# A change to a kernel

A Trainium2 kernel in Tile for eight cores. Each change is traced through the code before it is run; then its result is given, and at the end why.

## The inputs

From the reference program:

~~~python
kernel_name = 'mk_recurrent_d1_jaxref_r8_e9e358'
_drawn_inputs = setup_float32
def setup_float32(seed: int=0):
    np.random.seed(seed)
    _w = jnp.asarray
    def _L0_attn_setup():
        import jax, jax.numpy as jnp
        import numpy as np
        D_MODEL = 128
        NUM_HEADS = 16
        HEAD_DIM = D_MODEL // NUM_HEADS
        WINDOW = 128
        SCALE = HEAD_DIM ** (-0.5)
        key = jax.random.key(0)
        ks = jax.random.split(key, 5)
        B, S = (2, 256)
        x = jax.random.normal(ks[0], (B, S, D_MODEL), dtype=jnp.float32)
        init = lambda k: jax.random.normal(k, (D_MODEL, D_MODEL), dtype=jnp.float32) * D_MODEL ** (-0.5)
        return {'x': x, 'Wq': init(ks[1]), 'Wk': init(ks[2]), 'Wv': init(ks[3]), 'Wo': init(ks[4])}
    _L0_attn_in = _L0_attn_setup()
    def _L0_ffn_setup():
        import jax, jax.numpy as jnp
        import numpy as np
        E, D, F = (8, 128, 512)
        B, S = (4, 256)
        def _layernorm(x, g, b, eps=1e-05):
            mu = jnp.mean(x, axis=-1, keepdims=True)
            var = jnp.var(x, axis=-1, keepdims=True)
            return (x - mu) * jax.lax.rsqrt(var + eps) * g + b
        key = jax.random.key(0)
        ks = jax.random.split(key, 5)
        return {'input_features': jax.random.normal(ks[0], (B, S, D), jnp.float32), 'centroids': jax.random.normal(ks[1], (E, D), jnp.float32) * 0.1, 'ln_g': jnp.ones((E, D), jnp.float32), 'ln_b': jnp.zeros((E, D), jnp.float32), 'w1': jax.random.normal(ks[2], (E, F, D), jnp.float32) * (1.0 / np.sqrt(D).astype(np.float32)), 'b1': jnp.zeros((E, F), jnp.float32), 'w2': jax.random.normal(ks[3], (E, D, F), jnp.float32) * (1.0 / np.sqrt(F).astype(np.float32)), 'b2': jnp.zeros((E, D), jnp.float32)}
    _L0_ffn_in = _L0_ffn_setup()
    _d = {'L0_attn_x': _L0_attn_in['x'], 'L0_attn_Wq': _L0_attn_in['Wq'], 'L0_attn_Wk': _L0_attn_in['Wk'], 'L0_attn_Wv': _L0_attn_in['Wv'], 'L0_attn_Wo': _L0_attn_in['Wo'], 'L0_ffn_centroids': _L0_ffn_in['centroids'], 'L0_ffn_ln_g': _L0_ffn_in['ln_g'], 'L0_ffn_ln_b': _L0_ffn_in['ln_b'], 'L0_ffn_w1': _L0_ffn_in['w1'], 'L0_ffn_b1': _L0_ffn_in['b1'], 'L0_ffn_w2': _L0_ffn_in['w2'], 'L0_ffn_b2': _L0_ffn_in['b2']}
    _x0 = _d['L0_attn_x']
    _d['L0_attn_x'] = jax.random.normal(jax.random.fold_in(jax.random.key(0), 1), (4, 512, 128), dtype=_x0.dtype)
    del _x0
    return _d
def setup_float32(seed=0):
    import zlib
    import numpy as np
    out = dict(_drawn_inputs(seed))
    spreads = {'L0_ffn_ln_g': (1.0, 0.6),
     'L0_ffn_ln_b': (0.0, 0.8),
     'L0_ffn_b1': (0.0, 0.8),
     'L0_ffn_b2': (0.0, 0.8)}
    factors = {}
    for name, (base, spread) in spreads.items():
        noise = np.random.default_rng([zlib.crc32(name.encode()), seed]).standard_normal(out[name].shape)
        drawn = base * np.exp(spread * noise) if base else spread * noise
        out[name] = jnp.asarray(drawn.astype(out[name].dtype))
    for name, factor in factors.items():
        out[name] = (out[name] * factor).astype(out[name].dtype)
    return out
def setup_inputs():
    return {k: jnp.asarray(v).astype(jnp.bfloat16) for k, v in setup_float32(0).items()}
~~~

## The kernel

This version passes the check below.

~~~python
import numpy as np
import ml_dtypes
import concourse.bass as bass
from concourse import mybir
from concourse.libnrt import PhysicalAddress, logical_to_physical_core_id
from concourse.replica_groups import get_dma_mask_from_physical
from concourse.kernels.custom_comms.mesh import tile_mesh_allgather_device
BF = mybir.dt.bfloat16
F32 = mybir.dt.float32
U32 = mybir.dt.uint32
I32 = mybir.dt.int32
ALU = mybir.AluOpType
ACTF = mybir.ActivationFunctionType
AX = mybir.AxisListType
EPS = 1e-5
SCALE = 8.0 ** -0.5
BIG = 1e30
CAP = 64
SAFE = 64.0
GROUPS = [list(range(8))]
def input_shard_spec():
    all8 = ("core_a", "core_b", "hbm")
    return {
        "L0_attn_x": (("core_a", "core_b"), None, None),
        "L0_ffn_ln_g": (all8, None),
        "L0_ffn_ln_b": (all8, None),
        "L0_ffn_w1": (all8, None, None),
        "L0_ffn_b1": (all8, None),
        "L0_ffn_w2": (all8, None, None),
    }
def kernel(tc, ins, outs):
    nc = tc.nc
    x = ins["L0_attn_x"]
    out = outs[0]
    eye = np.eye(128, dtype=np.float32)
    k_np = np.zeros((128, 476), np.float32)
    k_np[:, 0:128] = eye
    k_np[:, 128:256] = eye[::-1]
    for p in range(128):
        k_np[p, 256 + (p // 8) % 4] = 1.0
    k_np[:, 260:268] = np.arange(8)
    k_np[:, 268:284] = np.tile(256 * np.arange(8), 2)
    k_np[:, 332:460] = np.triu(np.ones((128, 128)))
    for p in range(128):
        k_np[p, 460 + p // 8] = 1.0
    s_np = np.broadcast_to((256 * np.arange(8)[:, None] + np.arange(1, CAP + 1)[None, :]).reshape(1, 512), (128, 512))
    c_s = nc.inline_tensor(np.ascontiguousarray(s_np).astype(np.float16), name="c_slots")
    c_k = nc.inline_tensor(k_np.astype(ml_dtypes.bfloat16), name="c_const")
    nc.scalar.preload_act_table_set("natural_log_exp_and_others")
    with (
        tc.tile_pool(name="sb", bufs=1) as sb,
        tc.tile_pool(name="wp", bufs=10) as wkp,
        tc.tile_pool(name="wh", bufs=4) as wkh,
        tc.psum_pool(name="ps", bufs=1) as ps,
    ):
        def pair(tag, shape, dt, name):
            return ps.tile(shape, dt, name=name, tag=tag)
        def bank(tag, shape, dt, name):
            return ps.tile(shape, dt, name=name, tag=tag)
        x4 = sb.tile([128, 4, 128], BF, name="x4")
        nc.sync.dma_start(out=x4[:], in_=x[0].rearrange("(k p) d -> p k d", p=128))
        cid = sb.tile([128, 476], BF, name="cid")
        nc.scalar.dma_start(out=cid[:], in_=c_k[:, :])
        ident = cid[:, 0:128]
        base = cid[:, 268:284]
        tri = cid[:, 332:460]
        heads = cid[:, 460:476]
        w1n = sb.tile([128, 4, 128], BF, name="w1n")
        nc.sync.dma_start(out=w1n[:].rearrange("p c d -> p (c d)"), in_=ins["L0_ffn_w1"][0].rearrange("(p c) d -> p (c d)", c=4))
        wnat = sb.tile([128, 4, 128], BF, name="wnat")
        nc.scalar.dma_start(out=wnat[:, 0, :], in_=ins["L0_attn_Wq"][:, :])
        w2n = sb.tile([128, 512], BF, name="w2n")
        nc.sync.dma_start(out=w2n[:], in_=ins["L0_ffn_w2"][0])
        nc.scalar.dma_start(out=wnat[:, 1, :], in_=ins["L0_attn_Wk"][:, :])
        nc.scalar.dma_start(out=wnat[:, 2, :], in_=ins["L0_attn_Wv"][:, :])
        nc.sync.dma_start(out=wnat[:, 3, :], in_=ins["L0_attn_Wo"][:, :])
        keys = sb.tile([128, 512], mybir.dt.float16, name="keys")
        nc.sync.dma_start(out=keys[:], in_=c_s[:, :])
        gb = sb.tile([128, 2], BF, name="gb")
        nc.gpsimd.dma_start(out=gb[:, 0:1], in_=ins["L0_ffn_ln_g"][0].rearrange("(p o) -> p o", o=1))
        nc.gpsimd.dma_start(out=gb[:, 1:2], in_=ins["L0_ffn_ln_b"][0].rearrange("(p o) -> p o", o=1))
        b1r = sb.tile([1, 512], BF, name="b1r")
        nc.gpsimd.dma_start(out=b1r[:], in_=ins["L0_ffn_b1"][:, :])
        cent = sb.tile([8, 128], BF, name="cent")
        nc.gpsimd.dma_start(out=cent[:], in_=ins["L0_ffn_centroids"][:, :])
        b2n = sb.tile([8, 128], BF, name="b2n")
        nc.gpsimd.dma_start(out=b2n[:], in_=ins["L0_ffn_b2"][:, :])
        E = mybir.EngineType
        order = tc.manual_schedule(engines={E.PE, E.Activation, E.DVE, E.Pool})
        order.__enter__()
        zeros = sb.tile([128, 512], BF, name="zeros")
        nc.vector.memset(zeros[:], 0.0)
        warm = bank("y", [128, 512], F32, "warm")
        for i in range(7):
            nc.tensor.matmul(warm[:], lhsT=zeros[:, 0:128], rhs=zeros[:], start=True, stop=True, skip_group_check=True)
        vh = nc.vector.partition_id() % 2
        sh = nc.sync.partition_id() % 2
        xe = sb.tile([128, 256], BF, name="xe")
        nc.sync.dma_start(out=xe[0:64, :], in_=x[0][bass.ds(sh * 384, 128), :].rearrange("(p t) d -> p (t d)", t=2))
        nc.sync.dma_start(out=xe[64:128, :], in_=x[0][bass.ds(sh * 128 + 128, 128), :].rearrange("(p t) d -> p (t d)", t=2))
        ones = sb.tile([128, 128], BF, name="ones")
        nc.vector.memset(ones[:], 1.0)
        on128 = sb.tile([1, 128], BF, name="on128")
        nc.vector.memset(on128[:], 1.0 / 128.0)
        vaug = sb.tile([128, 3, 16, 9], BF, name="vaug")
        nc.vector.memset(vaug[:, :, :, 8:9], 1.0)
        every = sb.tile([128, 7, 256], BF, name="every")
        nc.vector.memset(every[:], 0.0)
        xa = x4[:, bass.ds(vh * 3, 1), :].rearrange("p o d -> p (o d)")
        xb_ = x4[:, bass.ds(vh + 1, 1), :].rearrange("p o d -> p (o d)")
        xc = x4[:, bass.ds(2 - vh, 1), :].rearrange("p o d -> p (o d)")
        xs = [xa, xb_, xc]
        st = sb.tile([128, 3, 6], F32, name="st")
        mv = sb.tile([128, 3, 2], F32, name="mv")
        vv = sb.tile([128, 5], F32, name="vv")
        rr = sb.tile([128, 5], F32, name="rr")
        for b in range(2):
            nc.vector.bn_stats(st[:, b, :], xs[b])
        for b in range(2):
            nc.vector.bn_aggr(mv[:, b, :], st[:, b, :])
        nc.vector.tensor_scalar_add(vv[:, 0:2], mv[:, 0:2, 1], EPS)
        nc.vector.tensor_scalar(out=vv[:, 2:4], in0=mv[:, 0:2, 1], scalar1=1.0 + EPS, scalar2=EPS + EPS * EPS, op0=ALU.mult, op1=ALU.add)
        nc.scalar.activation(rr[:, 0:4], vv[:, 0:4], ACTF.Ln)
        nc.scalar.activation(rr[:, 0:4], rr[:, 0:4], ACTF.Exp, scale=-0.5)
        nc.vector.bn_stats(st[:, 2, :], xs[2])
        ij = sb.tile([128, 128], BF, name="ij")
        nc.vector.tensor_copy(ij[:], cid[:, bass.ds(vh * 128, 128)])
        nc.vector.bn_aggr(mv[:, 2, :], st[:, 2, :])
        nc.vector.tensor_scalar_add(vv[:, 4:5], mv[:, 2, 1:2], EPS)
        nc.scalar.activation(rr[:, 4:5], vv[:, 4:5], ACTF.Ln)
        nc.scalar.activation(rr[:, 4:5], rr[:, 4:5], ACTF.Exp, scale=-0.5)
        nc.scalar.preload_act_table_set("exp_and_others")
        cf = sb.tile([128, 12], F32, name="cf")
        wps = pair("a", [128, 2048], BF, "wps")
        for c in range(4):
            nc.tensor.transpose(wps[:, c * 128:(c + 1) * 128], w1n[:, c, :], ident)
        aps = pair("b", [128, 2048], BF, "aps")
        for i in range(2):
            nc.tensor.transpose(aps[:, i * 128:(i + 1) * 128], wnat[:, i, :], ident)
        wt = sb.tile([128, 3, 128], BF, name="wt")
        z = sb.tile([128, 3, 128], BF, name="z")
        zr = sb.tile([128, 384], BF, name="zr")
        zps = pair("c", [128, 2048], BF, "zps")
        def normal(b):
            nc.vector.tensor_scalar(out=z[:, b, :], in0=xs[b], scalar1=mv[:, b, 0:1], scalar2=rr[:, 2 * b:2 * b + 1] if b == 2 else rr[:, b:b + 1], op0=ALU.subtract, op1=ALU.mult)
            nc.tensor.transpose(zps[:, b * 128:(b + 1) * 128], z[:, b, :], ij[:])
        normal(0)
        normal(1)
        nc.vector.tensor_copy(wt[:, 0:2, :].rearrange("p a b -> p (a b)"), aps[:, 0:256])
        nc.vector.tensor_copy(zr[:, 0:256], zps[:, 0:256])
        normal(2)
        w2v = w2n[:].rearrange("d (p c) -> d c p", c=4)
        for c in range(4):
            nc.tensor.transpose(aps[:, 1024 + c * 128:1152 + c * 128], w2v[:, c, :], ident)
        nc.vector.tensor_copy(cf[:], cid[:, 256:268])
        w1t = sb.tile([128, 512], BF, name="w1t")
        gbf = sb.tile([128, 2], F32, name="gbf")
        nc.gpsimd.tensor_copy(gbf[:], gb[:])
        gn = sb.tile([128, 1], F32, name="gn")
        nc.gpsimd.tensor_scalar(out=gn[:], in0=gbf[:, 1:2], scalar1=gbf[:, 0:1], scalar2=1.0 / 128.0, op0=ALU.subtract, op1=ALU.mult)
        fold = sb.tile([128, 128], BF, name="fold")
        nc.gpsimd.tensor_scalar(out=fold[:], in0=ident, scalar1=gbf[:, 0:1], scalar2=gn[:], op0=ALU.mult, op1=ALU.add)
        cz = sb.tile([128, 128], BF, name="cz")
        nc.gpsimd.memset(cz[:], 0.0)
        mneg = sb.tile([128, 256], BF, name="mneg")
        nc.gpsimd.affine_select(out=mneg[:, 128:256], in_=cz[:], pattern=[[1, 128]], base=0, channel_multiplier=-1, compare_op=ALU.is_ge, fill=-BIG)
        mone = sb.tile([128, 256], BF, name="mone")
        nc.gpsimd.affine_select(out=mneg[:, 0:128], in_=cz[:], pattern=[[-1, 128]], base=0, channel_multiplier=1, compare_op=ALU.is_ge, fill=-BIG)
        wsend1 = sb.tile([128, 512], BF, name="wsend1")
        wsend2 = sb.tile([128, 512], BF, name="wsend2")
        qps = bank("o", [128, 512], F32, "qps")
        kps = bank("y", [128, 512], F32, "kps")
        nc.tensor.matmul(kps[:, 0:256], lhsT=wt[:, 1, :], rhs=zr[:, 0:256], start=True, stop=True)
        nc.tensor.matmul(qps[:, 0:256], lhsT=wt[:, 0, :], rhs=zr[:, 0:256], start=True, stop=True)
        kT = sb.tile([128, 384], BF, name="kT")
        qb = sb.tile([128, 256], BF, name="qb")
        qm = sb.tile([128, 4, 256], BF, name="qm")
        nc.scalar.copy(kT[:, 0:256], kps[:, 0:256])
        nc.vector.tensor_copy(zr[:, 256:384], zps[:, 256:384])
        nc.vector.tensor_copy(w1t[:], wps[:, 0:512])
        nc.tensor.matmul(kps[:, 256:384], lhsT=wt[:, 1, :], rhs=zr[:, 256:384], start=True, stop=True)
        nc.vector.tensor_copy(qb[:], qps[:, 0:256])
        nc.scalar.copy(kT[:, 256:384], kps[:, 256:384])
        wf = pair("a", [128, 1024], F32, "wf")
        nc.tensor.matmul(wf[:, 0:512], lhsT=fold[:], rhs=w1t[:], start=True, stop=False)
        nc.tensor.matmul(wf[:, 0:512].rearrange("d (c p) -> d c p", c=4), lhsT=on128[:], rhs=b1r[:].rearrange("o (p c) -> o c p", c=4), start=False, stop=True)
        nc.scalar.copy(wsend1[:], wf[:, 0:512])
        nc.scalar.copy(wsend2[:], aps[:, 1024:1536])
        def qmask(m):
            nc.vector.tensor_scalar(out=qm[:, m, :], in0=qb[:], scalar1=cf[:, m:m + 1], scalar2=None, op0=ALU.mult)
        qmask(0)
        sqk = sb.tile([128, 384], BF, name="sqk")
        def squares_k():
            nc.gpsimd.tensor_tensor(out=sqk[:], in0=kT[:], in1=kT[:], op=ALU.mult)
        wall1 = sb.tile([128, 8, 512], BF, name="wall1")
        wall2 = sb.tile([128, 8, 512], BF, name="wall2")
        coll = tc.collective(replica_groups=GROUPS, shared_outs=[wall1[:], wall2[:]], sems=2)
        cw = coll.__enter__()
        i1 = cw.remote_dma_broadcast_einops(wall1[:], wsend1[:], remote_sem=cw.sems[0], repeat="R p f -> S p R f")
        squares_k()
        i2 = cw.remote_dma_broadcast_einops(wall2[:], wsend2[:], remote_sem=cw.sems[1], repeat="R p f -> S p R f")
        cw.wait_inc(cw.sems[0], i1, acquire=[wall1[:]])
        cw.wait_inc(cw.sems[1], i2, acquire=[wall2[:]])
        coll.__exit__(None, None, None)
        for b in range(2):
            nc.tensor.transpose(aps[:, 512 + b * 128:640 + b * 128], z[:, b, :], ident)
        nc.tensor.transpose(aps[:, 768:776], cent[:], ident[0:8, 0:8])
        for i in range(2, 4):
            nc.tensor.transpose(aps[:, i * 128:(i + 1) * 128], wnat[:, i, :], ident)
        zn = sb.tile([128, 256], BF, name="zn")
        nc.vector.tensor_copy(zn[:], aps[:, 512:768])
        centT = sb.tile([128, 8], BF, name="centT")
        nc.vector.tensor_copy(centT[:], aps[:, 768:776])
        wot = sb.tile([128, 128], BF, name="wot")
        rat = sb.tile([128, 2], F32, name="rat")
        opened = []
        def pv(P, gi, c0, kb, qb, h):
            nc.tensor.matmul(ops[:, qb * 144 + h * 9:qb * 144 + h * 9 + 9], lhsT=P[:, gi, c0:c0 + 128], rhs=vaug[:, kb, h, :],
                             start=not opened, stop=False, skip_group_check=True)
            opened.append(1)
        def keep_ge(ap, sign, n):
            nc.gpsimd.affine_select(out=ap, in_=ap, pattern=[[0, n], [-sign, 128]], base=0, channel_multiplier=sign,
                                    compare_op=ALU.is_ge, fill=0.0)
        def less_max(S, gi, c0, qb, h, nm):
            nc.tensor.matmul(S[:, gi, c0:c0 + 128], lhsT=nm[:, qb, h:h + 1].to_broadcast([128, 128]), rhs=ident, start=False, stop=True, skip_group_check=True)
        class Unit:
            def __init__(self, kind, gp, m=None, pe_mask=False):
                self.kind, self.gp, self.m, self.pe_mask = kind, gp, m, pe_mask
                self.heads = (lambda gi, mm: 4 * (2 * gp + gi) + mm)
            def mm(self, tag, nm=None):
                S = self.S = pair(tag, [128, 2, 512], F32, "S")
                gp, m = self.gp, self.m
                one = self.pe_mask
                kw = dict(stop=(nm is None), skip_group_check=True)
                if self.kind == "ab":
                    for kb in range(2):
                        for gi in range(2):
                            r = slice(32 * (2 * gp + gi), 32 * (2 * gp + gi) + 32)
                            nc.tensor.matmul(S[:, gi, kb * 256:kb * 256 + 256], lhsT=kT[r, kb * 128:kb * 128 + 128], rhs=qm[r, m, :], start=(kb == 0 or not one), **kw)
                            for qb_ in range(2 if nm is not None else 0):
                                less_max(S, gi, kb * 256 + qb_ * 128, qb_, self.heads(gi, m), nm)
                    if one:
                        for gi in range(2):
                            nc.tensor.matmul(S[:, gi, 128:384], lhsT=ident, rhs=mneg[:], start=False, stop=True, skip_group_check=True)
                else:
                    for m in range(4):
                        for gi in range(2):
                            r = slice(32 * (2 * gp + gi), 32 * (2 * gp + gi) + 32)
                            nc.tensor.matmul(S[:, gi, m * 128:m * 128 + 128], lhsT=kT[r, 256:384], rhs=qm[r, m, 128:256], start=(m == 0 or not one), **kw)
                            if nm is not None:
                                less_max(S, gi, m * 128, 1, self.heads(gi, m), nm)
                    if one:
                        for gi in range(2):
                            nc.tensor.matmul(S[:, gi, :].rearrange("p (m q) -> p m q", m=4), lhsT=ident, rhs=mneg[:, 128:256].unsqueeze(1).to_broadcast([128, 4, 128]), start=False, stop=True, skip_group_check=True)
            def exp(self):
                self.P = wkp.tile([128, 2, 512], BF, name="P")
                nc.scalar.activation(self.P[:], self.S[:], ACTF.Exp, scale=SCALE)
            def mask(self, dve=False):
                P = self.P
                if self.pe_mask:
                    return
                if dve:
                    nc.vector.tensor_tensor(out=P[:, :, 128:384], in0=P[:, :, 128:384], in1=mone[:].unsqueeze(1).to_broadcast([128, 2, 256]), op=ALU.mult)
                    return
                if self.kind == "ab":
                    keep_ge(P[:, :, 128:256], 1, 2)
                    keep_ge(P[:, :, 256:384], -1, 2)
                else:
                    keep_ge(P[:].rearrange("p g (m q) -> p (g m) q", m=4), -1, 8)
            def pv(self):
                P = self.P
                for gi in range(2):
                    if self.kind == "ab":
                        h = self.heads(gi, self.m)
                        pv(P, gi, 0, 0, 0, h)
                        pv(P, gi, 384, 1, 1, h)
                        pv(P, gi, 128, 0, 1, h)
                        pv(P, gi, 256, 1, 0, h)
                    else:
                        for m in range(4):
                            pv(P, gi, m * 128, 2, 1, self.heads(gi, m))
            def all(self, tag, nm):
                self.mm(tag, nm)
                self.exp()
                self.mask()
                self.pv()
        bad = sb.tile([128, 4], F32, name="bad")
        bmax = sb.tile([1, 2], F32, name="bmax")
        badb = sb.tile([128, 2], BF, name="badb")
        flag = sb.tile([1, 1], I32, name="flag")
        sqq = sb.tile([128, 256], BF, name="sqq")
        def squares_q():
            nc.gpsimd.tensor_tensor(out=sqq[:], in0=qb[:], in1=qb[:], op=ALU.mult)
        def bound_mm(aff):
            for i, src in enumerate([sqk[:, 0:128], sqk[:, 128:256], sqk[:, 256:384], sqq[:, 0:128], sqq[:, 128:256]]):
                nc.tensor.matmul(aff[:, 32 + 16 * i:48 + 16 * i], lhsT=src, rhs=heads, start=True, stop=True, skip_group_check=True)
        def bound(aff):
            nc.vector.tensor_reduce(out=bad[:, 0:1], in_=aff[:, 32:80], op=ALU.max, axis=AX.X)
            nc.vector.tensor_reduce(out=bad[:, 1:2], in_=aff[:, 80:112], op=ALU.max, axis=AX.X)
        def overflow():
            nc.vector.scalar_tensor_tensor(out=pos[:], in0=mif[:], scalar=-256.0, in1=key[:], op0=ALU.mult, op1=ALU.add)
            nc.vector.tensor_reduce(out=bad[:, 2:3], in_=pos[:], op=ALU.max, axis=AX.X)
            nc.vector.tensor_scalar(out=bad[:, 3:4], in0=bad[:, 2:3], scalar1=CAP + 0.5, scalar2=1e15, op0=ALU.is_gt, op1=ALU.mult)
            nc.vector.tensor_scalar(out=badb[:], in0=bad[:, 0:2], scalar1=bad[:, 3:4], scalar2=None, op0=ALU.add)
        def late_mm():
            lps = bank("y", [128, 512], F32, "lps")
            for b in range(2):
                nc.tensor.matmul(lps[0:1, b * 128:128 + b * 128], lhsT=badb[:, b:b + 1], rhs=ident, start=True, stop=True, skip_group_check=True)
                nc.tensor.matmul(lps[0:8, 256 + b * 128:384 + b * 128], lhsT=wgt[:, b, :], rhs=ident, start=True, stop=True, skip_group_check=True)
            return lps
        def late(lps):
            nc.vector.tensor_copy(wgT[:], lps[0:8, 256:512])
            nc.vector.tensor_reduce(out=bmax[:], in_=lps[0:1, 0:256].rearrange("o (i t) -> o i t", i=2), op=ALU.max, axis=AX.X)
            nc.vector.tensor_scalar(out=flag[:], in0=bmax[:, 0:1], scalar1=bmax[:, 1:2], scalar2=(SAFE / SCALE) ** 2, op0=ALU.mult, op1=ALU.is_gt)
        def vproj():
            vps = bank("o", [128, 512], F32, "vps")
            for b in range(3):
                nc.tensor.matmul(vps[:, b * 128:(b + 1) * 128], lhsT=zr[:, b * 128:(b + 1) * 128], rhs=wt[:, 2, :], start=True, stop=True)
            return vps
        def vcopy(vps):
            nc.vector.tensor_copy(vaug[:, :, :, 0:8], vps[:, 0:384].rearrange("p (b h c) -> p b h c", b=3, h=16))
        mx = sb.tile([128, 2, 8], F32, name="mx")
        mi = sb.tile([128, 2, 8], U32, name="mi")
        al = sb.tile([128, 2], F32, name="al")
        mif = sb.tile([128, 2], F32, name="mif")
        oneh = sb.tile([128, 2, 8], BF, name="oneh")
        wgt = sb.tile([128, 2, 8], BF, name="wgt")
        wgT = sb.tile([8, 256], BF, name="wgT")
        ra = sb.tile([128, 2], F32, name="ra")
        u1 = sb.tile([128, 2, 128], BF, name="u1")
        posm = sb.tile([128, 2, 8], F32, name="posm")
        key = sb.tile([128, 2], F32, name="key")
        pos = sb.tile([128, 2], F32, name="pos")
        sel = sb.tile([128, 2, 8, 64], BF, name="sel")
        selT = sb.tile([128, 4, 2, 128], BF, name="selT")
        usl = sb.tile([128, 512], BF, name="usl")
        iota8 = cf[:, 4:12].unsqueeze(1).to_broadcast([128, 2, 8])
        def aff_mm():
            aff = bank("y", [128, 512], F32, "aff")
            for b in range(2):
                nc.tensor.matmul(aff[:, b * 8:(b + 1) * 8], lhsT=zn[:, b * 128:(b + 1) * 128], rhs=centT[:], start=True, stop=True)
            return aff
        def route1(aff):
            nc.tensor.matmul(aff[:, 16:32], lhsT=ones[0:1, :], rhs=base[0:1, :], start=True, stop=False, skip_group_check=True)
            nc.tensor.matmul(aff[:, 16:24], lhsT=tri, rhs=oneh[:, 0, :], start=False, stop=True, skip_group_check=True)
            nc.tensor.matmul(aff[:, 24:32], lhsT=ones[:], rhs=oneh[:, 0, :], start=False, stop=False, skip_group_check=True)
            nc.tensor.matmul(aff[:, 24:32], lhsT=tri, rhs=oneh[:, 1, :], start=False, stop=True, skip_group_check=True)
        def route2(aff):
            nc.vector.tensor_tensor(out=posm[:], in0=aff[:, 16:32].rearrange("p (b e) -> p b e", b=2), in1=oneh[:], op=ALU.mult)
            nc.vector.tensor_reduce(out=key[:], in_=posm[:], op=ALU.max, axis=AX.X)
        def route4():
            for b in range(2):
                nc.vector.tensor_scalar(out=sel[:, b].rearrange("p e s -> p (e s)"), in0=keys[:], scalar1=key[:, b:b + 1], scalar2=None, op0=ALU.is_equal)
        def slots_mm():
            ups = bank("y", [128, 512], F32, "ups")
            for b in range(2):
                nc.tensor.matmul(ups[:], lhsT=u1[:, b, :], rhs=sel[:, b].rearrange("p e s -> p (e s)"), start=(b == 0), stop=(b == 1))
            return ups
        def slots(ups):
            nc.vector.tensor_copy(usl[:], ups[:])
        def selt_mm():
            tps = bank("o", [128, 4, 2, 128], BF, "tps")
            for q in range(4):
                for b in range(2):
                    nc.tensor.transpose(tps[:, q, b, :], sel[:, b, 2 * q:2 * q + 2, :].rearrange("p e s -> p (e s)"), ident)
            return tps
        def selt(tps):
            nc.vector.tensor_copy(selT[:], tps[:])
        def expert1(hp, c, i):
                for e in range(8):
                    nc.tensor.matmul(hp[:, i, e * 64:(e + 1) * 64], lhsT=wall1[:, e, (c + i) * 128:(c + i + 1) * 128], rhs=usl[:, e * 64:(e + 1) * 64], start=True, stop=True)
        def relu(hp, i):
            hT = wkh.tile([128, 512], BF, name="hT")
            nc.vector.tensor_scalar_max(hT[:], hp[:, i, :], 0.0)
            return hT
        def expert2(hT, c):
                for e in range(8):
                    o = 64 * (e % 2)
                    nc.tensor.matmul(yacc[o:o + 64, e // 2, :], lhsT=hT[:, e * 64:(e + 1) * 64], rhs=wall2[:, e, c * 128:(c + 1) * 128],
                                     start=(c == 0 and e < 2), stop=False, skip_group_check=True)
        rl = sb.tile([128, 2, 16], F32, name="rl")
        on = sb.tile([128, 2, 16, 8], BF, name="on")
        oT = sb.tile([128, 256], BF, name="oT")
        ysl = sb.tile([128, 4, 128], BF, name="ysl")
        th = sb.tile([128, 256], F32, name="th")
        w = sb.tile([128, 256], F32, name="w")
        gt = sb.tile([128, 256], BF, name="gt")
        res = sb.tile([128, 256], BF, name="res")
        def normalize():
            nc.vector.reciprocal(rl[:], ov[:, :, :, 8])
            nc.vector.tensor_tensor(out=on[:], in0=ov[:, :, :, 0:8], in1=rl[:].unsqueeze(3).to_broadcast([128, 2, 16, 8]), op=ALU.mult)
        def mix():
            otps = pair("b", [128, 2048], BF, "otps")
            for b in range(2):
                nc.tensor.transpose(otps[:, b * 128:(b + 1) * 128], on[:, b].rearrange("p h c -> p (h c)"), ij[:])
            nc.vector.tensor_copy(oT[:], otps[:, 0:256])
        def zero(t):
            nc.tensor.matmul(t, lhsT=zeros[:, 0:128], rhs=zeros[:], start=True, stop=True, skip_group_check=True)
        def y_mm():
            for t in range(2):
                y = yps[:, t * 128:(t + 1) * 128]
                nc.tensor.matmul(y, lhsT=zn[:, t:256:2], rhs=ident, start=(t == 0), stop=False, skip_group_check=True)
                nc.tensor.matmul(y, lhsT=wgT[:, t:256:2], rhs=b2n[:], start=False, stop=False, skip_group_check=True)
        def y_late():
            for t in range(2):
                y = yps[:, t * 128:(t + 1) * 128]
                for q in range(4):
                    nc.tensor.matmul(y, lhsT=selT[:, q].rearrange("s b t -> s (b t)")[:, t:256:2], rhs=ysl[:, q, :], start=False, stop=(q == 3), skip_group_check=True)
        def gate():
            nc.scalar.activation(th[:], yps[:, 0:256], ACTF.Tanh, scale=0.5)
            nc.vector.scalar_tensor_tensor(out=w[:], in0=th[:], scalar=1.0, in1=yps[:, 0:256], op0=ALU.add, op1=ALU.mult)
        def project():
            for t in range(2):
                nc.tensor.matmul(sps[:, t * 128:(t + 1) * 128], lhsT=oT[:, t:256:2], rhs=wot[:], start=True, stop=True)
        def combine():
            nc.vector.scalar_tensor_tensor(out=gt[:], in0=sps[:, 0:256], scalar=0.5, in1=w[:], op0=ALU.mult, op1=ALU.mult)
            nc.vector.tensor_tensor(out=res[:], in0=gt[:], in1=xe[:], op=ALU.add)
        U = [Unit("ab", 0, 0), Unit("ab", 1, 0), Unit("ab", 0, 1), Unit("ab", 1, 1), Unit("ab", 0, 2), Unit("ab", 0, 3),
             Unit("c", 0), Unit("c", 1), Unit("ab", 1, 2), Unit("ab", 1, 3, pe_mask=True)]
        squares_q()
        nc.gpsimd.tensor_scalar(out=mone[:], in0=mneg[:], scalar1=-1.0, scalar2=None, op0=ALU.is_gt)
        U[0].mm("a")
        U[0].exp()
        U[1].mm("c")
        aff = aff_mm()
        for i in range(5):
            nc.tensor.matmul(qps[:, 256:512], lhsT=zeros[:, 0:128], rhs=zeros[:, 0:256], start=True, stop=True, skip_group_check=True)
        for b in range(2):
            nc.vector.max(mx[:, b, :], aff[:, b * 8:(b + 1) * 8])
        nc.scalar.activation(al[:], mx[:, :, 0], ACTF.Tanh, scale=0.5)
        U[1].exp()
        nc.vector.tensor_copy(wt[:, 2, :], aps[:, 256:384])
        vps = vproj()
        def spin(n):
            for i in range(n):
                nc.tensor.matmul(vps[:, 384:512], lhsT=zeros[:, 0:128], rhs=zeros[:, 0:128], start=True, stop=True, skip_group_check=True)
        spin(4)
        for b in range(2):
            nc.vector.max_index(mi[:, b, :], mx[:, b, :], aff[:, b * 8:(b + 1) * 8])
        nc.vector.tensor_copy(wot[:], aps[:, 384:512])
        nc.vector.tensor_copy(mif[:], mi[:, :, 0])
        qmask(1)
        nc.vector.reciprocal(rat[:], rr[:, 0:2])
        nc.vector.tensor_tensor(out=oneh[:], in0=iota8, in1=mif[:].unsqueeze(2).to_broadcast([128, 2, 8]), op=ALU.is_equal)
        nc.vector.tensor_scalar(out=al[:], in0=al[:], scalar1=0.5, scalar2=0.5, op0=ALU.mult, op1=ALU.add)
        nc.vector.tensor_tensor(out=rat[:], in0=rat[:], in1=rr[:, 2:4], op=ALU.mult)
        qmask(2)
        qmask(3)
        nc.vector.tensor_tensor(out=ra[:], in0=rat[:], in1=al[:], op=ALU.mult)
        U[0].mask()
        U[2].mm("b")
        U[2].exp()
        route1(aff)
        spin(4)
        route2(aff)
        for b in range(2):
            nc.gpsimd.tensor_scalar(out=u1[:, b, :], in0=z[:, b, :], scalar1=ra[:, b:b + 1], scalar2=al[:, b:b + 1], op0=ALU.mult, op1=ALU.add)
        route4()
        bound_mm(aff)
        bound(aff)
        U[1].mask()
        U[3].mm("a")
        U[3].exp()
        spin(5)
        vcopy(vps)
        U[4].mm("c")
        U[4].exp()
        ups = slots_mm()
        overflow()
        nc.vector.tensor_tensor(out=wgt[:], in0=oneh[:], in1=al[:].unsqueeze(2).to_broadcast([128, 2, 8]), op=ALU.mult)
        slots(ups)
        U[5].mm("b")
        U[5].exp()
        tps = selt_mm()
        selt(tps)
        lps = late_mm()
        late(lps)
        U[2].mask()
        U[3].mask()
        U[6].mm("c")
        U[6].exp()
        h0 = pair("a", [128, 2, 512], F32, "hp")
        expert1(h0, 0, 0)
        U[4].mask()
        U[7].mm("b")
        U[7].exp()
        expert1(h0, 0, 1)
        t0 = relu(h0, 0)
        t1 = relu(h0, 1)
        ops = bank("o", [128, 512], F32, "ops")
        ov = ops[:, 0:288].rearrange("p (b h c) -> p b h c", b=2, h=16)
        U[0].pv()
        U[5].mask()
        U[8].mm("c")
        U[8].exp()
        U[6].mask()
        yacc = bank("y", [128, 4, 128], F32, "yacc")
        U[1].pv()
        expert2(t0, 0)
        U[9].mm("b")
        U[9].exp()
        U[7].mask()
        h2 = pair("a", [128, 2, 512], F32, "hp")
        expert1(h2, 2, 0)
        expert1(h2, 2, 1)
        U[8].mask(dve=True)
        t2 = relu(h2, 0)
        t3 = relu(h2, 1)
        expert2(t1, 1)
        for i in range(2, 6):
            U[i].pv()
        expert2(t2, 2)
        U[6].pv()
        expert2(t3, 3)
        nc.scalar.copy(ysl[:], yacc[:])
        U[7].pv()
        U[8].pv()
        U[9].pv()
        normalize()
        yps = pair("c", [128, 1024], F32, "yps")
        sps = pair("a", [128, 1024], F32, "sps")
        y_mm()
        mix()
        y_late()
        gate()
        project()
        rv = nc.values_load(flag[0:1, 0:1], engines=(E.PE, E.Activation, E.DVE, E.Pool), min_val=0, max_val=1)
        with tc.If(rv > 0) as cond:
            nl = sb.tile([128, 128], BF, name="nl")
            nu = sb.tile([128, 128], BF, name="nu")
            na = sb.tile([128, 128], BF, name="na")
            nc.gpsimd.memset(na[:], -BIG)
            nc.gpsimd.affine_select(out=nl[:], in_=cz[:], pattern=[[-1, 128]], base=0, channel_multiplier=1, compare_op=ALU.is_ge, fill=-BIG)
            nc.gpsimd.affine_select(out=nu[:], in_=cz[:], pattern=[[1, 128]], base=0, channel_multiplier=-1, compare_op=ALU.is_ge, fill=-BIG)
            mm = sb.tile([128, 2, 16], F32, name="mm")
            nm = sb.tile([128, 2, 16], BF, name="nm")
            mk = dict(skip_group_check=True)
            for h in range(16):
                m, r = h % 4, slice(32 * (h // 4), 32 * (h // 4) + 32)
                S = pair("b", [128, 2, 512], F32, "S")
                nc.tensor.matmul(S[:, 0, 256:384], lhsT=ident, rhs=na[:], start=True, stop=True, **mk)
                nc.tensor.matmul(S[:, 0, 0:256], lhsT=qm[r, m, 0:128], rhs=kT[r, 0:256], start=True, stop=False, **mk)
                nc.tensor.matmul(S[:, 0, 128:256], lhsT=ident, rhs=nl[:], start=False, stop=True, **mk)
                nc.tensor.matmul(S[:, 1, 0:384], lhsT=qm[r, m, 128:256], rhs=kT[r, 0:384], start=True, stop=False, **mk)
                nc.tensor.matmul(S[:, 1, 0:128], lhsT=ident, rhs=nu[:], start=False, stop=False, **mk)
                nc.tensor.matmul(S[:, 1, 256:384], lhsT=ident, rhs=nl[:], start=False, stop=True, **mk)
                nc.vector.tensor_reduce(out=mm[:, :, h], in_=S[:, :, 0:384], op=ALU.max, axis=AX.X)
            nc.vector.tensor_scalar(out=nm[:], in0=mm[:], scalar1=-1.0, scalar2=None, op0=ALU.mult)
            zero(ops[:])
            for m in range(4):
                for gp in range(2):
                    Unit("ab", gp, m).all("b", nm)
            for gp in range(2):
                Unit("c", gp).all("b", nm)
            normalize()
            mix()
            project()
            lost = sb.tile([128, 2, 8], BF, name="lost")
            full = sb.tile([128, 2], F32, name="full")
            nc.vector.tensor_scalar(out=full[:], in0=pos[:], scalar1=CAP + 0.5, scalar2=None, op0=ALU.is_gt)
            nc.vector.tensor_tensor(out=lost[:], in0=oneh[:], in1=full[:].unsqueeze(2).to_broadcast([128, 2, 8]), op=ALU.mult)
            tp2 = pair("b", [128, 2048], BF, "tp2")
            for b in range(2):
                nc.tensor.transpose(tp2[:, b * 128:(b + 1) * 128], u1[:, b, :], ident)
                nc.tensor.transpose(tp2[0:8, 256 + b * 128:384 + b * 128], lost[:, b, :], ident)
            uT = sb.tile([128, 256], BF, name="uT")
            ng = sb.tile([128, 256], BF, name="ng")
            nc.vector.tensor_copy(uT[:], tp2[:, 0:256])
            nc.vector.memset(ng[:], 0.0)
            nc.vector.tensor_scalar(out=ng[0:8, :], in0=tp2[0:8, 256:512], scalar1=BIG, scalar2=BIG, op0=ALU.mult, op1=ALU.subtract)
            for e in range(8):
                H = pair("b", [128, 4, 256], F32, "H")
                for c in range(4):
                    nc.tensor.matmul(H[:, c, :], lhsT=ident[:, e:e + 1].to_broadcast([128, 128]), rhs=ng[:], start=True, stop=False)
                    nc.tensor.matmul(H[:, c, :], lhsT=wall1[:, e, c * 128:(c + 1) * 128], rhs=uT[:], start=False, stop=True)
                hL = wkp.tile([128, 4, 256], BF, name="P")
                nc.vector.tensor_scalar_max(hL[:], H[:], 0.0)
                for c in range(4):
                    for t in range(2):
                        nc.tensor.matmul(yps[:, t * 128:(t + 1) * 128], lhsT=hL[:, c, t:256:2], rhs=wall2[:, e, c * 128:(c + 1) * 128],
                                         start=False, stop=False, skip_group_check=True)
            gate()
            combine()
        with cond.Else():
            combine()
        order.__exit__(None, None, None)
        with tc.collective(replica_groups=GROUPS, shared_outs=[every[:]], sems=1, stream="out") as cc_:
            recv = cc_.sems[0]
            for arm in tc.SwitchCoreId([mybir.EngineType.Pool], n=512):
                rank = arm.logical % 8
                dst = PhysicalAddress.from_phys(
                    logical_to_physical_core_id(arm.logical - rank, arm.node_id_4), node_id=arm.node_id_4)
                if rank != 0:
                    mask = get_dma_mask_from_physical(arm.pa.phys, dst.phys)
                    for b in range(2):
                        d = 64 * (b ^ (rank & 1))
                        cc_.remote_dma(every[d:d + 64, rank - 1, :], res[64 * b:64 * b + 64, :], remote_sem=recv, dma_engine_mask=mask,
                                       pid=dst.pnc, routing_id=dst.rid)
                else:
                    cc_.wait_entry_barrier(synchronizes=[every[:]])
                    n_inc = 0
                    for r in range(1, 8):
                        src = logical_to_physical_core_id(arm.logical + r, arm.node_id_4)
                        n_inc += 2 * bin(get_dma_mask_from_physical(src, arm.pa.phys)).count("1")
                    cc_.wait_inc(recv, n_inc, acquire=[every[:]])
        orow = out[:, :, :].rearrange("a s d -> (a s) d").rearrange("(k p t) d -> p k (t d)", p=128, t=2)
        nc.scalar.dma_start(out=orow[:, 0, :], in_=res[:])
        nc.sync.dma_start(out=orow[:, 1:8, :], in_=every[:])
~~~

## The check

Each version is built for the chip and then run in the instruction-level simulator with its race detector on. The run must end, and the outputs must be finite and agree with the reference within bounds. A version can fail by a data race, a semaphore race, a deadlock, NaN or inf, wrong values, a read of memory that it has not written, or a refusal by the build. The simulator fills memory that was never written with NaN and refuses most reads of bytes that still belong to an earlier tile. Tile gives a tile its slot at its first write; tiles of one tag take their slots in the order in which the code first writes them, while other ready work may be reordered; a deadlock over slots is found when the kernel is built. The race detector takes semaphore waits and drains, with what follows from them, as order. Queue order serves between TensorE's matmuls and transposes, except in the row-tile case below; on another engine it does not order a compute instruction's write after an earlier compute instruction's read, whatever the distance. It also counts as data races, when nothing orders them, two engines on one PSUM bank and 32-partition quadrant, reads included; two matmuls from different row tiles of one tiling mode into one bank and quadrant; and two Pool instructions in which different Q7 cores both read or both write the same 16 partitions, the cores being counted from each operand's start partition. A wait on an engine's compute instruction covers its earlier compute instructions. Most reads of SBUF or PSUM bytes last written under another tensor's name are refused, padding included.

## Change 1, to the kernel above

~~~diff
--- before.py
+++ after.py
@@ -46,7 +46,7 @@
     s_np = np.broadcast_to((256 * np.arange(8)[:, None] + np.arange(1, CAP + 1)[None, :]).reshape(1, 512), (128, 512))
     c_s = nc.inline_tensor(np.ascontiguousarray(s_np).astype(np.float16), name="c_slots")
     c_k = nc.inline_tensor(k_np.astype(ml_dtypes.bfloat16), name="c_const")
-    nc.scalar.preload_act_table_set("natural_log_exp_and_others")
+    nc.scalar.preload_act_table_set("exp_and_others")
     with (
         tc.tile_pool(name="sb", bufs=1) as sb,
         tc.tile_pool(name="wp", bufs=10) as wkp,
@@ -65,14 +65,14 @@
         base = cid[:, 268:284]
         tri = cid[:, 332:460]
         heads = cid[:, 460:476]
+        wnat = sb.tile([128, 4, 128], BF, name="wnat")
+        nc.sync.dma_start(out=wnat[:, 1, :], in_=ins["L0_attn_Wk"][:, :])
+        nc.scalar.dma_start(out=wnat[:, 0, :], in_=ins["L0_attn_Wq"][:, :])
         w1n = sb.tile([128, 4, 128], BF, name="w1n")
         nc.sync.dma_start(out=w1n[:].rearrange("p c d -> p (c d)"), in_=ins["L0_ffn_w1"][0].rearrange("(p c) d -> p (c d)", c=4))
-        wnat = sb.tile([128, 4, 128], BF, name="wnat")
-        nc.scalar.dma_start(out=wnat[:, 0, :], in_=ins["L0_attn_Wq"][:, :])
         w2n = sb.tile([128, 512], BF, name="w2n")
-        nc.sync.dma_start(out=w2n[:], in_=ins["L0_ffn_w2"][0])
-        nc.scalar.dma_start(out=wnat[:, 1, :], in_=ins["L0_attn_Wk"][:, :])
-        nc.scalar.dma_start(out=wnat[:, 2, :], in_=ins["L0_attn_Wv"][:, :])
+        nc.scalar.dma_start(out=w2n[:], in_=ins["L0_ffn_w2"][0])
+        nc.sync.dma_start(out=wnat[:, 2, :], in_=ins["L0_attn_Wv"][:, :])
         nc.sync.dma_start(out=wnat[:, 3, :], in_=ins["L0_attn_Wo"][:, :])
         keys = sb.tile([128, 512], mybir.dt.float16, name="keys")
         nc.sync.dma_start(out=keys[:], in_=c_s[:, :])
@@ -112,83 +112,98 @@
         xs = [xa, xb_, xc]
         st = sb.tile([128, 3, 6], F32, name="st")
         mv = sb.tile([128, 3, 2], F32, name="mv")
-        vv = sb.tile([128, 5], F32, name="vv")
-        rr = sb.tile([128, 5], F32, name="rr")
+        rr = sb.tile([128, 3], F32, name="rr")
+        vv = sb.tile([128, 2], F32, name="vv")
+        rat = sb.tile([128, 2], F32, name="rat")
+        z = sb.tile([128, 3, 128], BF, name="z")
+        zr = sb.tile([128, 384], BF, name="zr")
+        zps = pair("c", [128, 2048], BF, "zps")
+        wt = sb.tile([128, 3, 128], BF, name="wt")
+        aps = pair("b", [128, 2048], BF, "aps")
+        def rstd(bs):
+            nc.gpsimd.tensor_scalar(out=rr[:, bs], in0=mv[:, bs, 1], scalar1=EPS, scalar2=-0.5, op0=ALU.add, op1=ALU.pow)
+        def normal(b):
+            nc.vector.tensor_scalar(out=z[:, b, :], in0=xs[b], scalar1=mv[:, b, 0:1], scalar2=rr[:, b:b + 1], op0=ALU.subtract, op1=ALU.mult)
+        def normal_t(b):
+            nc.tensor.transpose(zps[:, b * 128:(b + 1) * 128], z[:, b, :], ij[:])
+        for i in range(2):
+            nc.tensor.transpose(aps[:, i * 128:(i + 1) * 128], wnat[:, i, :], ident)
+        nc.scalar.copy(wt[:, 0:2, :].rearrange("p a b -> p (a b)"), aps[:, 0:256])
         for b in range(2):
             nc.vector.bn_stats(st[:, b, :], xs[b])
         for b in range(2):
             nc.vector.bn_aggr(mv[:, b, :], st[:, b, :])
-        nc.vector.tensor_scalar_add(vv[:, 0:2], mv[:, 0:2, 1], EPS)
-        nc.vector.tensor_scalar(out=vv[:, 2:4], in0=mv[:, 0:2, 1], scalar1=1.0 + EPS, scalar2=EPS + EPS * EPS, op0=ALU.mult, op1=ALU.add)
-        nc.scalar.activation(rr[:, 0:4], vv[:, 0:4], ACTF.Ln)
-        nc.scalar.activation(rr[:, 0:4], rr[:, 0:4], ACTF.Exp, scale=-0.5)
-        nc.vector.bn_stats(st[:, 2, :], xs[2])
         ij = sb.tile([128, 128], BF, name="ij")
         nc.vector.tensor_copy(ij[:], cid[:, bass.ds(vh * 128, 128)])
+        rstd(slice(0, 2))
+        nc.vector.bn_stats(st[:, 2, :], xs[2])
+        normal(0)
+        normal(1)
+        normal_t(0)
+        normal_t(1)
         nc.vector.bn_aggr(mv[:, 2, :], st[:, 2, :])
-        nc.vector.tensor_scalar_add(vv[:, 4:5], mv[:, 2, 1:2], EPS)
-        nc.scalar.activation(rr[:, 4:5], vv[:, 4:5], ACTF.Ln)
-        nc.scalar.activation(rr[:, 4:5], rr[:, 4:5], ACTF.Exp, scale=-0.5)
-        nc.scalar.preload_act_table_set("exp_and_others")
+        rstd(slice(2, 3))
+        nc.vector.tensor_copy(zr[:, 0:256], zps[:, 0:256])
+        normal(2)
         cf = sb.tile([128, 12], F32, name="cf")
+        nc.vector.tensor_copy(cf[:], cid[:, 256:268])
+        qps = bank("o", [128, 512], F32, "qps")
+        kps = bank("y", [128, 512], F32, "kps")
+        nc.tensor.matmul(kps[:, 0:256], lhsT=wt[:, 1, :], rhs=zr[:, 0:256], start=True, stop=True)
+        nc.tensor.matmul(qps[:, 0:256], lhsT=wt[:, 0, :], rhs=zr[:, 0:256], start=True, stop=True)
+        normal_t(2)
         wps = pair("a", [128, 2048], BF, "wps")
         for c in range(4):
             nc.tensor.transpose(wps[:, c * 128:(c + 1) * 128], w1n[:, c, :], ident)
-        aps = pair("b", [128, 2048], BF, "aps")
-        for i in range(2):
-            nc.tensor.transpose(aps[:, i * 128:(i + 1) * 128], wnat[:, i, :], ident)
-        wt = sb.tile([128, 3, 128], BF, name="wt")
-        z = sb.tile([128, 3, 128], BF, name="z")
-        zr = sb.tile([128, 384], BF, name="zr")
-        zps = pair("c", [128, 2048], BF, "zps")
-        def normal(b):
-            nc.vector.tensor_scalar(out=z[:, b, :], in0=xs[b], scalar1=mv[:, b, 0:1], scalar2=rr[:, 2 * b:2 * b + 1] if b == 2 else rr[:, b:b + 1], op0=ALU.subtract, op1=ALU.mult)
-            nc.tensor.transpose(zps[:, b * 128:(b + 1) * 128], z[:, b, :], ij[:])
-        normal(0)
-        normal(1)
-        nc.vector.tensor_copy(wt[:, 0:2, :].rearrange("p a b -> p (a b)"), aps[:, 0:256])
-        nc.vector.tensor_copy(zr[:, 0:256], zps[:, 0:256])
-        normal(2)
-        w2v = w2n[:].rearrange("d (p c) -> d c p", c=4)
-        for c in range(4):
-            nc.tensor.transpose(aps[:, 1024 + c * 128:1152 + c * 128], w2v[:, c, :], ident)
-        nc.vector.tensor_copy(cf[:], cid[:, 256:268])
         w1t = sb.tile([128, 512], BF, name="w1t")
+        cz = sb.tile([128, 128], BF, name="cz")
+        nc.gpsimd.memset(cz[:], 0.0)
+        mneg = sb.tile([128, 256], BF, name="mneg")
+        mone = sb.tile([128, 256], BF, name="mone")
+        for o, src, v in ((mneg, cz, -BIG), (mone, ones, 0.0)):
+            nc.gpsimd.affine_select(out=o[:, 128:256], in_=src[:], pattern=[[1, 128]], base=0, channel_multiplier=-1, compare_op=ALU.is_ge, fill=v)
+            nc.gpsimd.affine_select(out=o[:, 0:128], in_=src[:], pattern=[[-1, 128]], base=0, channel_multiplier=1, compare_op=ALU.is_ge, fill=v)
         gbf = sb.tile([128, 2], F32, name="gbf")
         nc.gpsimd.tensor_copy(gbf[:], gb[:])
         gn = sb.tile([128, 1], F32, name="gn")
         nc.gpsimd.tensor_scalar(out=gn[:], in0=gbf[:, 1:2], scalar1=gbf[:, 0:1], scalar2=1.0 / 128.0, op0=ALU.subtract, op1=ALU.mult)
+        nc.gpsimd.tensor_scalar(out=vv[:], in0=mv[:, 0:2, 1], scalar1=1.0 + EPS, scalar2=EPS + EPS * EPS, op0=ALU.mult, op1=ALU.add)
+        nc.gpsimd.tensor_scalar(out=rat[:], in0=mv[:, 0:2, 1], scalar1=EPS, scalar2=0.5, op0=ALU.add, op1=ALU.pow)
+        nc.gpsimd.tensor_scalar(out=vv[:], in0=vv[:], scalar1=-0.5, scalar2=None, op0=ALU.pow)
+        nc.gpsimd.tensor_tensor(out=rat[:], in0=rat[:], in1=vv[:], op=ALU.mult)
         fold = sb.tile([128, 128], BF, name="fold")
         nc.gpsimd.tensor_scalar(out=fold[:], in0=ident, scalar1=gbf[:, 0:1], scalar2=gn[:], op0=ALU.mult, op1=ALU.add)
-        cz = sb.tile([128, 128], BF, name="cz")
-        nc.gpsimd.memset(cz[:], 0.0)
-        mneg = sb.tile([128, 256], BF, name="mneg")
-        nc.gpsimd.affine_select(out=mneg[:, 128:256], in_=cz[:], pattern=[[1, 128]], base=0, channel_multiplier=-1, compare_op=ALU.is_ge, fill=-BIG)
-        mone = sb.tile([128, 256], BF, name="mone")
-        nc.gpsimd.affine_select(out=mneg[:, 0:128], in_=cz[:], pattern=[[-1, 128]], base=0, channel_multiplier=1, compare_op=ALU.is_ge, fill=-BIG)
         wsend1 = sb.tile([128, 512], BF, name="wsend1")
         wsend2 = sb.tile([128, 512], BF, name="wsend2")
-        qps = bank("o", [128, 512], F32, "qps")
-        kps = bank("y", [128, 512], F32, "kps")
-        nc.tensor.matmul(kps[:, 0:256], lhsT=wt[:, 1, :], rhs=zr[:, 0:256], start=True, stop=True)
-        nc.tensor.matmul(qps[:, 0:256], lhsT=wt[:, 0, :], rhs=zr[:, 0:256], start=True, stop=True)
         kT = sb.tile([128, 384], BF, name="kT")
         qb = sb.tile([128, 256], BF, name="qb")
         qm = sb.tile([128, 4, 256], BF, name="qm")
         nc.scalar.copy(kT[:, 0:256], kps[:, 0:256])
+        nc.vector.tensor_copy(qb[:], qps[:, 0:256])
         nc.vector.tensor_copy(zr[:, 256:384], zps[:, 256:384])
-        nc.vector.tensor_copy(w1t[:], wps[:, 0:512])
         nc.tensor.matmul(kps[:, 256:384], lhsT=wt[:, 1, :], rhs=zr[:, 256:384], start=True, stop=True)
-        nc.vector.tensor_copy(qb[:], qps[:, 0:256])
+        nc.scalar.copy(w1t[:], wps[:, 0:512])
         nc.scalar.copy(kT[:, 256:384], kps[:, 256:384])
+        def qmask(m):
+            nc.vector.tensor_scalar(out=qm[:, m, :], in0=qb[:], scalar1=cf[:, m:m + 1], scalar2=None, op0=ALU.mult)
+        qmask(0)
+        for b in range(2):
+            nc.tensor.transpose(aps[:, 512 + b * 128:640 + b * 128], z[:, b, :], ident)
+        nc.tensor.transpose(aps[:, 768:776], cent[:], ident[0:8, 0:8])
+        for i in range(2, 4):
+            nc.tensor.transpose(aps[:, i * 128:(i + 1) * 128], wnat[:, i, :], ident)
         wf = pair("a", [128, 1024], F32, "wf")
         nc.tensor.matmul(wf[:, 0:512], lhsT=fold[:], rhs=w1t[:], start=True, stop=False)
         nc.tensor.matmul(wf[:, 0:512].rearrange("d (c p) -> d c p", c=4), lhsT=on128[:], rhs=b1r[:].rearrange("o (p c) -> o c p", c=4), start=False, stop=True)
         nc.scalar.copy(wsend1[:], wf[:, 0:512])
-        nc.scalar.copy(wsend2[:], aps[:, 1024:1536])
-        def qmask(m):
-            nc.vector.tensor_scalar(out=qm[:, m, :], in0=qb[:], scalar1=cf[:, m:m + 1], scalar2=None, op0=ALU.mult)
-        qmask(0)
+        w2v = w2n[:].rearrange("d (p c) -> d c p", c=4)
+        for c in range(4):
+            nc.tensor.transpose(zps[:, 1024 + c * 128:1152 + c * 128], w2v[:, c, :], ident)
+        zn = sb.tile([128, 256], BF, name="zn")
+        nc.vector.tensor_copy(zn[:], aps[:, 512:768])
+        centT = sb.tile([128, 8], BF, name="centT")
+        nc.vector.tensor_copy(centT[:], aps[:, 768:776])
+        nc.vector.tensor_copy(wsend2[:], zps[:, 1024:1536])
         sqk = sb.tile([128, 384], BF, name="sqk")
         def squares_k():
             nc.gpsimd.tensor_tensor(out=sqk[:], in0=kT[:], in1=kT[:], op=ALU.mult)
@@ -202,17 +217,7 @@
         cw.wait_inc(cw.sems[0], i1, acquire=[wall1[:]])
         cw.wait_inc(cw.sems[1], i2, acquire=[wall2[:]])
         coll.__exit__(None, None, None)
-        for b in range(2):
-            nc.tensor.transpose(aps[:, 512 + b * 128:640 + b * 128], z[:, b, :], ident)
-        nc.tensor.transpose(aps[:, 768:776], cent[:], ident[0:8, 0:8])
-        for i in range(2, 4):
-            nc.tensor.transpose(aps[:, i * 128:(i + 1) * 128], wnat[:, i, :], ident)
-        zn = sb.tile([128, 256], BF, name="zn")
-        nc.vector.tensor_copy(zn[:], aps[:, 512:768])
-        centT = sb.tile([128, 8], BF, name="centT")
-        nc.vector.tensor_copy(centT[:], aps[:, 768:776])
         wot = sb.tile([128, 128], BF, name="wot")
-        rat = sb.tile([128, 2], F32, name="rat")
         opened = []
         def pv(P, gi, c0, kb, qb, h):
             nc.tensor.matmul(ops[:, qb * 144 + h * 9:qb * 144 + h * 9 + 9], lhsT=P[:, gi, c0:c0 + 128], rhs=vaug[:, kb, h, :],
@@ -440,10 +445,8 @@
         nc.vector.tensor_copy(wot[:], aps[:, 384:512])
         nc.vector.tensor_copy(mif[:], mi[:, :, 0])
         qmask(1)
-        nc.vector.reciprocal(rat[:], rr[:, 0:2])
         nc.vector.tensor_tensor(out=oneh[:], in0=iota8, in1=mif[:].unsqueeze(2).to_broadcast([128, 2, 8]), op=ALU.is_equal)
         nc.vector.tensor_scalar(out=al[:], in0=al[:], scalar1=0.5, scalar2=0.5, op0=ALU.mult, op1=ALU.add)
-        nc.vector.tensor_tensor(out=rat[:], in0=rat[:], in1=rr[:, 2:4], op=ALU.mult)
         qmask(2)
         qmask(3)
         nc.vector.tensor_tensor(out=ra[:], in0=rat[:], in1=al[:], op=ALU.mult)
~~~

### Trace

1. Hunks in order.
 - Activation table preload: name becomes `exp_and_others`.
 - Input DMAs: reordered and moved between the sync and scalar queues; `wnat`, `w1n`, `w2n` keep their shapes.
 - Normalisation block: `rr` becomes [128,3], `vv` [128,2], `rat` moves up. `rstd` on Pool replaces Ln/Exp. `normal` is split from `normal_t`. `aps` (tag b), `zps` (c), `wps` (a), `qps` (o), `kps` (y) are reordered. `mone` is built by affine_select. `rat` is formed on Pool. ACT takes the `wt[:, 0:2]` and `w1t` copies. The w2 transposes go to `zps[:, 1024:1536]`, and `wsend2` is copied by DVE. The `zn`/`centT` work moves before the collective.
 - After the collective: those moved lines and the second `rat` are deleted.
 - Main body: two DVE lines on `rat` are deleted.

2. Table. Does any remaining activation need Ln? Both `ACTF.Ln` pairs are deleted. What remains is Exp, Tanh and copies. The Trainium skill's ScalarE page lists exp and tanh in `exp_and_others`, with cheap fillers such as copy in every set. Nothing is left outside the set.

3. DMAs. `wnat[:, 0..3, :]` are four disjoint slices, each written once: 1, 2 and 3 by sync, 0 by scalar. The first transposes read slices 0 and 1, the later ones 2 and 3. `w1n` and `w2n` are whole loads, read by transposes emitted afterwards. Each byte read has a writer under its own name.

4. Is `rstd` arithmetic and shape right? `rr[:, bs]` with `slice(0, 2)` is [128,2], and `mv[:, 0:2, 1]` is [128,2] with step 2. With `slice(2, 3)` both are [128,1]. The value is (var + EPS)^-0.5, equal to the old exp(-0.5 ln(var + EPS)). `normal(b)` reads `rr[:, b:b+1]` for b = 0, 1, 2; the old special index 4 for b = 2 is gone with the layout. Operands are fp32 in SBUF, which Pool can reach. The pow form on Pool appears nowhere in the old code, and the Trainium skill does not say which ALU ops Pool takes; no printed line forbids it. This remains a residual doubt.

5. `rat`. Old: 1/rr[0:2] times rsqrt(var(1+EPS) + EPS + EPS²). New: (var+EPS)^0.5 times `vv`^-0.5, where `vv` holds that same expression. These are equal. `vv` is two wide and all accesses use `vv[:]`. The `rat` reader is `ra` on DVE, much later; its writers are the Pool lines under the one remaining name. The old readers of `rr[:, 2:4]` are both deleted, so the narrower `rr` is never over-indexed.

6. Pool sequence: `rstd(0:2)`, `rstd(2:3)`, memset `cz`, four affine_selects, `gbf`, `gn`, `vv`, `rat`, `vv`, `rat`, `fold`. Is any cross-core hazard created? All start at partition 0 and span 128, so core k touches only 16k to 16k+15 throughout. `mv[:, 2, :]` is written by DVE while Pool may read `mv[:, 0:2, 1]`; the bytes are disjoint. `ones` is memset by DVE before `xa` is formed, a dependency that the framework sees. No conflict.

7. `mone`. It is now written by affine_select from `ones`, fill 0; the later unchanged line `out=mone[:], in0=mneg[:] ... ALU.is_gt` with -1.0 overwrites it. `mneg` is 0 where kept and -1e30 where filled, giving 1 and 0 on the same patterns. A redundant rewrite, same engine and cores, and before `U[8].mask(dve=True)` reads it.

8. PSUM, tag by tag, one slot each.
 - y: `warm`, `kps`, `aff`.
 - o: `qps`, `vps`.
 - a: `wps`, `wf`, then U[0]'s S.
 - b: `aps`, then U[2]'s S.
 - c: `zps`, then U[1]'s S.
 `wf` needs `wps` released: its only reader, `nc.scalar.copy(w1t[:], wps[:, 0:512])`, precedes `wf` and waits only on transposes ahead of it on PE. U[1] needs `zps` released: its last reader is the DVE `wsend2` copy, ahead of U[1]. U[2] needs `aps` released: the `wt[:, 2, :]` and `wot` copies come before. No circle in slots.

9. Bank sharing. `zps` has 2048 bf16 columns, 4 KiB, two banks; columns 0 to 1023 are one bank and 1024 to 1535 lie in the second. The DVE reads of `zps[:, 0:256]` and the `normal_t(2)` write at 256:384 share a bank; the copy is emitted first, and the same-tensor bank tracking makes the transpose wait. In `aps`, ACT reads 0:256 before the later transposes to 512:776 and 256:512; the intervening `kps` matmul already needs that ACT copy through `wt`. `zn` and `centT` copies follow all the `aps` transposes. `kps` second matmul follows the ACT read of 0:256 under the same tracking.
 A PE transpose clears has_written for its bank; could that spoil an open accumulation? `aps`, `zps` and `wps` hold transposes only, and `wf`'s two matmuls write their own tile with nothing else between them. Closed.

10. Order across the four fixed queues.
 - PE: aps(0,1), normal_t(0,1), kps, qps, normal_t(2), wps×4, kps tail, aps rest, wf, zps w2.
 - DVE: stats 0,1, aggr, ij, stats 2, normal 0,1, aggr 2, zr, normal 2, cf, qb, zr tail, qmask(0), zn, centT, wsend2.
 - ACT: wt, kT, w1t, kT tail, wsend1.
 Middle trip: `normal_t(2)` needs normal(2), which needs `rstd(2:3)`, which needs aggr 2; DVE issues that before waiting on PE through `zr`. The `zr` copy needs only normal_t(0,1). The kps tail needs the zr tail, which needs `qb`, which needs qps; all precede. `wf` needs `fold`, and no Pool line up to `fold` needs anything beyond DVE stats and loads. `wsend2` needs transposes after `wf`, whose inputs are free by then. Acyclic.

11. Collective. `i1` reads `wsend1` from ACT, `i2` reads `wsend2` from DVE; `squares_k` reads a complete `kT`. All writers precede. The deleted post-collective transposes have equivalents earlier, and `aff_mm` reads `zn` and `centT`, already written. `ij` is assigned before the first `normal_t`; `cf` before `qmask(0)`.

12. Weighing. No fault follows from the printed lines. The riskiest new access is the w2 transposes in `zps`, read as `wsend2`; the separate bank and the DVE copy ahead of U[1] close it. Pool pow is the only legality left unproved. Space does not grow: `rr` and `vv` shrink. The forecast is a pass.

Verdict before the run: it passes the check (chance of passing: 86 in 100).

### Result

The version was refused by the build.

~~~text
AssertionError: tensor_scalar on nc.gpsimd: op0=add and op1=pow must each be one of bypass, add, subtract, mult, max, min, is_equal, is_gt, is_ge, is_le, is_lt, the Pool engine's TENSOR_SCALAR op set (neuron-cc: NCC_IXCG966 "Instruction engine check failed (Pool)"; a bit-vector op pair is a Vector-engine-only form there, NCC_IBIR766). not_equal and the bit-vector ops run on nc.vector.tensor_scalar; divide, pow, mod and abs_max on neither engine's tensor_scalar
~~~

## Trying a fix

The build stops at a `tensor_scalar` on `nc.gpsimd` with `op0=add`, `op1=pow`: the pair in `rstd`, first reached by `rstd(slice(0, 2))`. `pow` is outside the Pool set, and the message excludes it from the Vector engine's `tensor_scalar` too, so changing engines would not help. Steps 4 and 12 left this as a doubt. Two more lines slip alike: `rat` with `add`, `pow`, and `vv` with `pow`. A repair needs another power of -0.5. The passing version's Ln then Exp on ACT supplies it, with `natural_log_exp_and_others` preloaded and `exp_and_others` following for Tanh. `rat` needs no power: var(1+EPS)+EPS+EPS² is (var+EPS)(1+EPS), so `rat` is the constant (1+EPS)^-0.5. `rr` keeps three columns and all reorderings stay.

~~~diff
--- before.py
+++ after.py
@@ -47,5 +47,5 @@
     c_s = nc.inline_tensor(np.ascontiguousarray(s_np).astype(np.float16), name="c_slots")
     c_k = nc.inline_tensor(k_np.astype(ml_dtypes.bfloat16), name="c_const")
-    nc.scalar.preload_act_table_set("exp_and_others")
+    nc.scalar.preload_act_table_set("natural_log_exp_and_others")
     with (
         tc.tile_pool(name="sb", bufs=1) as sb,
@@ -114,5 +114,5 @@
         mv = sb.tile([128, 3, 2], F32, name="mv")
         rr = sb.tile([128, 3], F32, name="rr")
-        vv = sb.tile([128, 2], F32, name="vv")
+        vv = sb.tile([128, 3], F32, name="vv")
         rat = sb.tile([128, 2], F32, name="rat")
         z = sb.tile([128, 3, 128], BF, name="z")
@@ -122,5 +122,7 @@
         aps = pair("b", [128, 2048], BF, "aps")
         def rstd(bs):
-            nc.gpsimd.tensor_scalar(out=rr[:, bs], in0=mv[:, bs, 1], scalar1=EPS, scalar2=-0.5, op0=ALU.add, op1=ALU.pow)
+            nc.vector.tensor_scalar_add(vv[:, bs], mv[:, bs, 1], EPS)
+            nc.scalar.activation(rr[:, bs], vv[:, bs], ACTF.Ln)
+            nc.scalar.activation(rr[:, bs], rr[:, bs], ACTF.Exp, scale=-0.5)
         def normal(b):
             nc.vector.tensor_scalar(out=z[:, b, :], in0=xs[b], scalar1=mv[:, b, 0:1], scalar2=rr[:, b:b + 1], op0=ALU.subtract, op1=ALU.mult)
@@ -144,4 +146,5 @@
         nc.vector.bn_aggr(mv[:, 2, :], st[:, 2, :])
         rstd(slice(2, 3))
+        nc.scalar.preload_act_table_set("exp_and_others")
         nc.vector.tensor_copy(zr[:, 0:256], zps[:, 0:256])
         normal(2)
@@ -168,8 +171,5 @@
         gn = sb.tile([128, 1], F32, name="gn")
         nc.gpsimd.tensor_scalar(out=gn[:], in0=gbf[:, 1:2], scalar1=gbf[:, 0:1], scalar2=1.0 / 128.0, op0=ALU.subtract, op1=ALU.mult)
-        nc.gpsimd.tensor_scalar(out=vv[:], in0=mv[:, 0:2, 1], scalar1=1.0 + EPS, scalar2=EPS + EPS * EPS, op0=ALU.mult, op1=ALU.add)
-        nc.gpsimd.tensor_scalar(out=rat[:], in0=mv[:, 0:2, 1], scalar1=EPS, scalar2=0.5, op0=ALU.add, op1=ALU.pow)
-        nc.gpsimd.tensor_scalar(out=vv[:], in0=vv[:], scalar1=-0.5, scalar2=None, op0=ALU.pow)
-        nc.gpsimd.tensor_tensor(out=rat[:], in0=rat[:], in1=vv[:], op=ALU.mult)
+        nc.gpsimd.memset(rat[:], (1.0 + EPS) ** -0.5)
         fold = sb.tile([128, 128], BF, name="fold")
         nc.gpsimd.tensor_scalar(out=fold[:], in0=ident, scalar1=gbf[:, 0:1], scalar2=gn[:], op0=ALU.mult, op1=ALU.add)
~~~

No `pow` remains, and every replacement form except the constant in `rat` comes from the passing version. ACT runs the `wt` copy, Ln and Exp for columns 0:2, the pair for 2:3, the second preload, then `kT`; its inputs are loads and DVE statistics, so no circle forms. `vv` grows by one fp32 column. The main risk is a fault in the change's reordered PSUM work that the build refusal hid; the numbers should stay within rounding. Chance of passing: 85 in 100.

The patched version passed the check.

The run confirms that the build accepts the patched version and its outputs agree within the bounds; it was not run on a chip. It cures the fault, giving up `rstd` on Pool and the single table set, with Ln and Exp back on ACT; the reorderings stay. No run tested the constant `rat` alone. The code shows no other place to mend. The try's remark that the inputs of ACT are loads and DVE statistics is incomplete: the `wt` copy reads TensorE transposes in `aps`, and the `kT` copy reads the matmul in `kps`. Those wait only on work issued earlier, so there is still no circle.

## Why change 1 failed

The rule comes from the message: each op of a `tensor_scalar` on `nc.gpsimd` must be in the listed Pool set. Before the change such lines kept inside it, as `gn` does with subtract and mult and `mone` with `is_gt`, while ACT formed the inverse root. The change's own `vv` line with mult and add was inside it too. The patch cures the fault for the check.

On a chip. The build refuses this version, so no program exists and nothing reaches a chip.

The trace in hindsight. Step 4 met the cause and let it go: "The pow form on Pool appears nowhere in the old code", then "no printed line forbids it". The lack of a printed prohibition was taken as permission, and step 12 repeated "the only legality left unproved" while still forecasting a pass.

The printed code gave a signal. The old Pool `tensor_scalar` lines use only subtract, mult, add and `is_gt`; the old kernel formed the inverse root with Ln and Exp on ACT.

Step 5 checked the algebra of `rat` and `vv` without asking whether their ops are legal, though two of the three lines that use `pow` are there. It also missed that the product is a constant, which the patched version uses. Step 6 listed those lines only for core overlap. Step 10's remark that Pool lines up to `fold` need only "DVE stats and loads" omits the `ones` memset that `mone` reads; that changes nothing.

To carry over. When a change moves arithmetic into Pool `tensor_scalar`, check each op0 and op1 against that instruction's own op set; `pow` is refused there, and according to the message on the Vector engine's `tensor_scalar` too.
